# A change to a kernel

A Trainium2 kernel in raw Bass. Each change is traced through the code before it is run; then its result is given, and at the end why.

## The inputs

From the reference program:

~~~python
kernel_name = 'mk_early_fusion_d1_tok_img768_r4_c3cc66'
~~~

The reference program's inputs, by name, type and shape:

~~~text
x: float32 [8, 3, 512, 192]
txt: float32 [8, 32, 192]
L0_tok_freq_bands: float32 [6]
L0_tok_W: float32 [192, 6912]
L0_attn_w_qkv: float32 [12, 3, 192, 64]
L0_attn_w_o: float32 [768, 192]
L0_ffn_phi: float32 [4, 256, 192]
L0_ffn_w1: float32 [4, 192, 768]
L0_ffn_b1: float32 [4, 768]
L0_ffn_w2: float32 [4, 768, 192]
L0_ffn_b2: float32 [4, 192]
~~~

## The kernel

This version passes the check below. Parts that the changes do not touch are left out, as marked.

~~~python
from contextlib import ExitStack
import concourse.bass as bass
from concourse import mybir
F32 = mybir.dt.float32
F32R = mybir.dt.float32r
ACT = mybir.ActivationFunctionType
ALU = mybir.AluOpType
AXX = mybir.AxisListType.X
AXXY = mybir.AxisListType.XY
P = 128
NB, NX, NT, D = 8, 512, 32, 192
N = NX + NT
TQ = [128, 128, 128, 128, 32]
NTILE = len(TQ)
HALF = N // 2
D1 = D - P
BANDS = 6
CH = 5
# ... lines 19 to 21 left out
TWO_PI = 6.2831845
HALF_PI = 1.5707963
NH, HD = 12, 64
NP = NH // 2
NE, NS, FH = 4, 256, 768
ES = NE * NS
NM = ES // P
FM = FH // P
class Tally:
    def __init__(self, sem, per):
        self.sem, self.per = sem, per
    def start(self, eng, ahead=0):
        if self.per > ahead:
            eng.sem_inc(self.sem, self.per - ahead)
    def wait(self, eng, it, k):
        eng.wait_ge(self.sem, it * self.per + (self.per + k))
def tok_phase(nc, sem, h, aps):
    x_d, w_d, f_d, txt_d = aps
    NU = CH * 3
# ... lines 41 to 44 left out
    with ExitStack() as ctx:
        def sb(name, shape, dt=F32):
            return ctx.enter_context(nc.sbuf_tensor(name, shape, dt))
# ... lines 48 to 51 left out
        whole = sb("tok_whole", [P, 2, NX])
# ... lines 53 to 57 left out
        w_in = sem("tok_w_in")
        f_in = sem("tok_f_in")
        txt_in = sem("tok_txt_in")
        const_ok = sem("tok_const_ok")
# ... lines 62 to 131 left out
        def _(act):
# ... lines 133 to 135 left out
            with act.Fori(0, NB) as b:
                for u in range(NU):
                    c, s = u // 3, u % SLOTS
                    feat_used.wait(act, b, u - SLOTS + 1)
                    if c < CH - 1:
# ... lines 141 to 144 left out
                        act.activation(feat[:, s, 1, :, :], absturn[:, s, :, :], ACT.Sin, bias=sc[:, 2:3],
                                       scale=-TWO_PI).then_inc(feat_ok.sem, 1)
                    else:
                        abs_ok.wait(act, b, u + 1)
                        act.activation(feat[:, s, 0, :, :], turn[:, s, :, :], ACT.Sin, bias=sc[:, 1:2],
                                       scale=sc[:, 0:1]).then_inc(feat_ok.sem, 1)
# ... lines 151 to 178 left out
def rows_of(h, batch, t, c0=0, c1=D):
    rows = h[0:TQ[t], bass.ds(batch * NTILE + t, 1), c0:c1]
    return rows.rearrange("p o d -> p (o d)")
class LayerNorm:
    def __init__(self, sem, name, h, hn, stats, mv, rstd):
        self.h, self.hn, self.stats, self.mv, self.rstd = h, hn, stats, mv, rstd
# ... lines 185 to 187 left out
        self.rstd_ok = Tally(sem(name + "_rstd"), 2)
        self.hn_ok = Tally(sem(name + "_hn"), NTILE)
        self.taken = sem(name + "_taken")
    def start(self, dve, ahead):
        for s in (self.stats_ok, self.mv_ok, self.hn_ok):
            s.start(dve, s.per if ahead else 0)
    def sums(self, dve, batch, t):
        dve.bn_stats(self.stats[0:TQ[t], t, :], rows_of(self.h, batch, t)).then_inc(self.stats_ok.sem, 1)
    def moments(self, dve, it, t):
        self.stats_ok.wait(dve, it, t + 1)
        take_wait(dve, self.taken)
        dve.bn_aggr(self.mv[0:TQ[t], t, :], self.stats[0:TQ[t], t, :]).then_inc(self.mv_ok.sem, 1)
    def scale(self, pool, it):
        self.mv_ok.wait(pool, it, NTILE)
        take_wait(pool, self.taken)
        pool.tensor_scalar(self.rstd[:, 0, :], self.mv[:, :, 1], EPS, None, ALU.add).then_inc(self.rstd_ok.sem, 1)
        self.rstd_ok.wait(pool, it, 1)
        pool.tensor_tensor(self.rstd[:, 1, :], self.rstd[:, 0, :], self.rstd[:, 2, :],
                           ALU.pow).then_inc(self.rstd_ok.sem, 1)
    def apply(self, dve, it, batch, t):
        self.rstd_ok.wait(dve, it, 2)
        for c0, c1, o in self.pieces:
            last = dve.tensor_scalar(self.hn[0:TQ[t], t, o:o + c1 - c0], rows_of(self.h, batch, t, c0, c1),
                                     self.mv[0:TQ[t], t, 0:1], self.rstd[0:TQ[t], 1, t:t + 1],
                                     ALU.subtract, ALU.mult)
        last.then_inc(self.hn_ok.sem, 1)
    def whole(self, dve, it, batch):
        for t in range(NTILE):
            self.sums(dve, batch, t)
        for t in range(NTILE):
            self.moments(dve, it, t)
        for t in range(NTILE):
            self.apply(dve, it, batch, t)
def ahead(it):
    return isinstance(it, int)
def take_wait(eng, taken):
    eng.sem_inc(taken, 1)
# ... lines 225 to 252 left out
def swapped(steps, first, second):
    out, at = [], None
    for s in steps:
# ... lines 256 to 258 left out
        else:
            out.append(s)
            at = len(out) - 1 if s[0] == second else None
    return out
def attn_phase(nc, sem, h, aps):
# ... lines 264 to 272 left out
    NSLOT, NBANK = len(slot_of), len(bank_of)
    with ExitStack() as ctx:
        def sb(name, shape, dt=F32):
            return ctx.enter_context(nc.sbuf_tensor(name, shape, dt))
        def ps(name, shape):
            return ctx.enter_context(nc.psum_tensor(name, shape, F32))
        ident = sb("at_ident", [P, P])
        hn = sb("at_hn", [P, NTILE, 2 * P])
# ... lines 281 to 283 left out
        x0h, x0l, x1s = (sb(n, [P, N], F32R) for n in ("at_x0h", "at_x0l", "at_x1s"))
        w0h, w0l, w1h = (sb(n, [P, W3], F32R) for n in ("at_w0h", "at_w0l", "at_w1h"))
# ... lines 286 to 290 left out
        q_s = sb("at_q_s", [P, 2, 2, N], F32R)
# ... lines 292 to 297 left out
        slots = [ps(f"at_slot{i}", [P, 2, 512]) for i in range(2)]
# ... lines 299 to 301 left out
        w_in = [sem(f"at_w_in{i}") for i in range(3)]
        ident_ok = sem("at_ident_ok")
        w_hi, w_lo, w_sent = sem("at_w_hi"), sem("at_w_lo"), sem("at_const")
        ln = LayerNorm(sem, "at_ln", h, hn, stats, mv, rstd)
# ... lines 306 to 309 left out
        tr_h, tr_l = Tally(sem("at_tr_h"), 2), Tally(sem("at_tr_l"), 2)
        v_h, v_l = Tally(sem("at_v_h"), NTILE), Tally(sem("at_v_l"), NTILE)
        proj_h, proj_l = Tally(sem("at_proj_h"), NH), Tally(sem("at_proj_l"), NH)
        stacked = [Tally(sem(f"at_stacked{i}"), NP // 2 * 128) for i in range(2)]
# ... lines 314 to 319 left out
        taken = sem("at_taken")
        pro_full = sem("at_pro_full")
# ... lines 322 to 326 left out
        def full_wait(eng, it, step):
            if ahead(it):
                eng.wait_ge(pro_full, PRO.index(step) + 1)
            else:
                slot_full.wait(eng, it, slot_of[step] + 1)
# ... lines 332 to 342 left out
        def wait_slot_free(eng, b, k):
# ... lines 344 to 346 left out
            unit = slot_users[(k - back) % NSLOT]
            kind = unit[0]
            tally, count = {
# ... lines 350 to 354 left out
            tally.wait(eng, b, count - (tally.per if k < back else 0))
        def wait_bank_free(eng, b, k):
            prev = (k - 2) % NBANK
            unit = list(bank_of)[prev]
            if unit[0] == "T":
                ptr_l.wait(eng, b, unit[1] * 6 + unit[2] + 1 - (ptr_l.per if k < 2 else 0))
            else:
                added.wait(eng, b, 2 * unit[1] + 2 - (added.per if k < 2 else 0))
        @block.sync
        def _(sp):
            stacked[0].start(sp, 128)
            stacked[1].start(sp)
            sp.dma_start(stage[:, 0:W3], w0_d).then_inc(w_in[0], 16)
            sp.dma_start(stage[:, W3:2 * W3], w1_d).then_inc(w_in[1], 16)
            sp.wait_ge(w_lo, 2)
            sp.dma_start(stage[:, 0:NH * D], wo_d).then_inc(w_in[2], 16)
            def stack(it, p):
                s = stacked[p % 2].sem
                a, z = slice(0, HD), slice(HD, P)
                proj_l.wait(sp, it, qk_index[("QK", p, 0)] + 1)
                for dst, src in ((q_s[a, p % 2, 0], qk_h[a, 0]), (q_s[z, p % 2, 0], q_l[a]),
                                 (q_s[z, p % 2, 1], qk_h[z, 0]), (q_s[a, p % 2, 1], q_l[z])):
                    sp.dma_start(dst.bitcast(F32), src.bitcast(F32)).then_inc(s, 16)
                proj_h.wait(sp, it, qk_index[("QK", p, 1)] + 1)
                for dst, src in ((k_s[a, p % 2, 0], qk_h[a, 1]), (k_s[z, p % 2, 0], qk_h[a, 1]),
                                 (k_s[z, p % 2, 1], qk_h[z, 1]), (k_s[a, p % 2, 1], qk_h[z, 1])):
                    sp.dma_start(dst.bitcast(F32), src.bitcast(F32)).then_inc(s, 16)
            stack(-1, 0)
# ... lines 383 to 388 stand in the diff
            pool.memset(ident[:, :], 0.0).then_inc(ident_ok, 1)
            pool.memset(rstd[:, :, :], -0.5).then_inc(ident_ok, 1)
            pool.memset(mv[:, :, :], 1.0).then_inc(ident_ok, 1)
            pool.memset(rowsum[:, :, :], 1.0).then_inc(ident_ok, 1)
            pool.wait_ge(ident_ok, 4)
            pool.affine_select(out=ident[:, :], in_=ident[:, :], compare_op=ALU.not_equal, fill=1.0, base=0,
                               pattern=[[-1, P]], channel_multiplier=1).then_inc(ident_ok, 1)
            ln.scale(pool, -1)
            with pool.Fori(0, NB) as b:
                ln.scale(pool, b)
        @block.scalar
        def _(act):
            for s in (v_h, exp_ok, ptr_h, out_h):
                s.start(act)
            tr_h.start(act, 2)
            proj_h.start(act, 2)
            act.wait_ge(w_in[0], 16)
            act.activation(w0h[:, :], stage[:, 0:W3], ACT.Copy).then_inc(w_hi, 1)
            act.wait_ge(w_in[1], 16)
            act.activation(w1h[:, :], stage[:, W3:2 * W3], ACT.Copy).then_inc(w_hi, 1)
            act.wait_ge(w_in[2], 16)
            act.activation(woh[:, :, :].rearrange("p h d -> p (h d)"), stage[:, 0:NH * D],
                           ACT.Copy).then_inc(w_hi, 1)
            act.wait_ge(ident_ok, 5)
            act.wait_ge(w_lo, 3)
            def run(order, b):
                for step in order:
                    kind = step[0]
                    if kind == "TR":
                        full_wait(act, b, step)
                        src = slots[slot_of[step] % 2][:, :, :].rearrange("p a n -> p (a n)")[:, 0:N]
                        act.activation((x1s if step[1] else x0h)[:, :], src, ACT.Copy).then_inc(tr_h.sem, 1)
                    elif kind == "V":
                        t = step[1]
                        v_full.wait(act, b, t + 1)
                        for a in range(2):
                            src = v_halves(t)[a][0:TQ[t], 0:6 * HD].rearrange("p (h n) -> p h n", n=HD)
                            last = act.activation(v_s[0:TQ[t], t, 6 * a:6 * a + 6, 0:HD], src, ACT.Copy)
                        last.then_inc(v_h.sem, 1)
                    elif kind == "QK":
                        p, m = step[1:]
                        full_wait(act, b, step)
                        if not ahead(b):
                            stacked[pair_before(p) % 2].wait(act, b, stack_count(pair_before(p)))
                        act.activation(qk_h[:, m, :].rearrange("p (a n) -> p a n", a=2), slot_view(slot_of[step], P, HALF),
                                       ACT.Copy, scale=(0.125 if m == 0 else 1.0)).then_inc(proj_h.sem, 1)
# ... lines 435 to 447 left out
                    elif kind == "PV" and step[2] == NTILE - 1:
                        o_full.wait(act, b, step[1] + 1)
                        act.activation(o_h[:, :].rearrange("p (a n) -> p a n", a=2), o_ps[:, :, 0:HALF],
                                       ACT.Copy).then_inc(out_h.sem, 1)
# ... lines 452 to 455 left out
        def _(dve):
# ... lines 457 to 461 left out
            dve.wait_ge(w_hi, 1)
            dve.tensor_tensor(w0l[:, :], stage[:, 0:W3], w0h[:, :].bitcast(F32), ALU.subtract).then_inc(w_lo, 1)
            dve.wait_ge(w_hi, 2)
            dve.tensor_tensor(w1l[:, :], stage[0:D1, W3:2 * W3], w1h[0:D1, :].bitcast(F32),
                              ALU.subtract).then_inc(w_lo, 1)
            dve.wait_ge(w_hi, 3)
            dve.tensor_tensor(wol[:, :, :].rearrange("p h d -> p (h d)"), stage[:, 0:NH * D],
                              woh[:, :, :].rearrange("p h d -> p (h d)").bitcast(F32),
                              ALU.subtract).then_inc(w_lo, 1)
            dve.wait_ge(ident_ok, 5)
            def run(order, b):
                for step in order:
                    kind = step[0]
                    if kind in ("LS", "LM", "LA"):
                        following = (b + 1) % NB
# ... lines 477 to 482 left out
                    if kind == "TR":
                        m = step[1]
                        src = slots[slot_of[step] % 2][:, :, :].rearrange("p a n -> p (a n)")
                        tr_h.wait(dve, b, m + 1)
                        if m == 0:
                            dve.tensor_tensor(x0l[:, :], src[:, 0:N], x0h[:, :].bitcast(F32),
                                              ALU.subtract).then_inc(tr_l.sem, 1)
                        else:
                            dve.tensor_tensor(x1s[D1:P, :], src[D1:P, 0:N], x1s[D1:P, :].bitcast(F32),
                                              ALU.subtract).then_inc(tr_l.sem, 1)
                    elif kind == "V":
                        t = step[1]
                        v_h.wait(dve, b, t + 1)
                        for a in range(2):
                            src = v_halves(t)[a][0:TQ[t], 0:6 * HD].rearrange("p (h n) -> p h n", n=HD)
# ... lines 498 to 501 left out
                    elif kind == "QK":
                        p, m = step[1:]
                        proj_h.wait(dve, b, qk_index[step] + 1)
                        low = (k_l[:, p % 2, :] if m else q_l[:, :]).rearrange("p (a n) -> p a n", a=2)
                        dve.scalar_tensor_tensor(low, slot_view(slot_of[step], P, HALF), (1.0 if m else 0.125),
                                                 qk_h[:, m, :].rearrange("p (a n) -> p a n", a=2).bitcast(F32),
                                                 ALU.mult, ALU.subtract).then_inc(proj_l.sem, 1)
                    elif kind == "S":
                        n, i = step[1:]
                        tq = TQ[i]
                        full_wait(dve, b, step)
# ... lines 513 to 524 left out
                    elif kind == "PV" and step[2] == NTILE - 1:
                        out_h.wait(dve, b, step[1] + 1)
                        dve.tensor_tensor(o_l[:, :].rearrange("p (a n) -> p a n", a=2), o_ps[:, :, 0:HALF],
                                          o_h[:, :].rearrange("p (a n) -> p a n", a=2).bitcast(F32),
                                          ALU.subtract).then_inc(out_l.sem, 1)
                    elif kind == "Y":
# ... lines 531 to 533 left out
                        full_wait(dve, b, step)
                        for t, tq in enumerate(TQ):
                            if t < 4:
                                src = slots[slot_of[step] % 2][0:tq, t // 2, (t % 2) * D:(t % 2 + 1) * D]
                            else:
                                bank_full.wait(dve, b, bank_of[step] + 1)
                                src = banks[bank_of[step] % 2][0:tq, 0:D]
                            row = rows_of(h, b, t)
# ... lines 542 to 549 left out
        def _(pe):
            for s in (slot_full, bank_full, o_full, v_full):
                s.start(pe)
            pe.wait_ge(w_lo, 3)
            pe.wait_ge(ident_ok, 5)
            def run(order, b):
                for step in order:
                    kind = step[0]
                    done = slot_full.sem if not ahead(b) else pro_full
                    if step in slot_of:
                        slot = slots[slot_of[step] % 2]
                        if not ahead(b):
                            wait_slot_free(pe, b, slot_of[step])
                        elif PRO.index(step) == 1:
                            tr_l.wait(pe, b, 1)
                        elif PRO.index(step) == 3:
                            proj_l.wait(pe, b, qk_index[step])
                    if kind == "TR":
                        m = step[1]
                        ln.hn_ok.wait(pe, b, NTILE)
                        take_wait(pe, taken)
                        flat = slot[:, :, :].rearrange("p a n -> p (a n)")
# ... lines 572 to 575 left out
                    elif kind == "V":
                        t = step[1]
                        if t == 0:
                            tr_l.wait(pe, b, 0)
# ... lines 580 to 585 left out
                        rows = slice(t * P, t * P + TQ[t])
                        for a in range(2):
                            cols = slice(2 * NH * HD + a * 6 * HD, 2 * NH * HD + (a + 1) * 6 * HD)
# ... lines 589 to 595 left out
                    elif kind == "QK":
                        p, m = step[1:]
                        if p == 0:
                            tr_l.wait(pe, b, 2)
                        cols = slice(m * NH * HD + p * P, m * NH * HD + (p + 1) * P)
                        for a in range(2):
                            rows = slice(a * HALF, (a + 1) * HALF)
# ... lines 603 to 608 left out
                    elif kind == "S":
                        n, i = step[1:]
                        tq, par, e = TQ[i], n // 2 % 2, n % 2
                        if i == 0 and e == 0:
                            stacked[par].wait(pe, b, stack_count(n // 2))
# ... lines 614 to 622 left out
                    elif kind == "T":
# ... lines 624 to 629 left out
                        take_wait(pe, taken)
# ... lines 631 to 641 left out
                    elif kind == "PV":
# ... lines 643 to 648 left out
                        for a in range(2):
                            q = slice(a * HALF, (a + 1) * HALF)
# ... lines 651 to 654 left out
                        if t == NTILE - 1:
                            last.then_inc(o_full.sem, 1)
                    elif kind == "Y":
                        n = step[1]
                        out_l.wait(pe, b, n + 1)
                        for t, tq in enumerate(TQ):
                            if t < 4:
                                dst = slot[0:tq, t // 2, (t % 2) * D:(t % 2 + 1) * D]
                            else:
                                wait_bank_free(pe, b, bank_of[step])
                                dst = banks[bank_of[step] % 2][0:tq, 0:D]
                            rows = slice(t * P, t * P + tq)
                            for j, (lhs, rhs) in enumerate(((o_h, woh), (o_l, woh), (o_h, wol))):
                                last = pe.matmul(dst, lhs[:, rows], rhs[:, n, :], start=(j == 0), stop=(j == 2))
                            if t == 3:
                                last.then_inc(done, 1)
                        last.then_inc(bank_full.sem, 1)
# ... lines 672 to 718 stand in the diff
        rc_ok = Tally(sem("ff_rc_ok"), 1)
# ... lines 720 to 783 stand in the diff
            pool.memset(sumc[:, :], 1.0).then_inc(const_ok, 1)
# ... lines 785 to 805 stand in the diff
                        maxd.wait(act, b, m + 1)
                        act.activation(disp[:, m, :], slot(u)[:, 0:N], ACT.Exp, bias=nmd[:, m:m + 1],
                                       accum_out=sumd[:, m:m + 1]).then_inc(disp_exp.sem, 1)
                    elif kind == "DT":
# ... lines 810 to 815 stand in the diff
                        ms = range(4) if part == 0 else range(4, FM)
                        for m in ms:
                            last = act.activation(hid[:, e % 2, m, :], slot(u)[:, (m - ms[0]) * NS:(m - ms[0] + 1) * NS],
                                                  ACT.Gelu_apprx_tanh, bias=b1[:, e * FM + m:e * FM + m + 1])
# ... lines 820 to 862 stand in the diff
                        for st in range(2):
                            last = dve.tensor_tensor(y[:, 2 * e + st, :], slot(u)[:, st * D:(st + 1) * D],
                                                     b2[:, e, :], ALU.add)
                        last.then_inc(y_ok.sem, 1)
                    elif kind == "O":
                        t, tq = u[1], TQ[u[1]]
# ... lines 869 to 912 stand in the diff
                        for t, tq in enumerate(TQ):
                            last = pe.transpose(out[:, t * P:t * P + tq], comb[0:tq, t, u[1] * P:(u[1] + 1) * P],
# ... lines 915 to 943 stand in the diff
                        for st in range(2):
                            for m in range(FM):
                                last = pe.matmul(out[:, st * D:(st + 1) * D], hid[:, e % 2, m, st * P:(st + 1) * P],
                                                 w2[:, e, m, :], start=(m == 0), stop=(m == FM - 1))
# ... lines 948 to 956 stand in the diff
                        phi0_d, phi1_d, w1a_d, w1b_d, b1_d, w2_d, b2_d, out_d):
    with ExitStack() as ctx:
        def sem(name):
            return ctx.enter_context(nc.semaphore(name))
        h = ctx.enter_context(nc.sbuf_tensor("h", [P, NB * NTILE, D], F32))
        tok_phase(nc, sem, h, (x_d, wtok_d, f_d, txt_d))
        attn_phase(nc, sem, h, (w0_d, w1_d, wo_d))
        ffn_phase(nc, sem, h, (phi0_d, phi1_d, w1a_d, w1b_d, b1_d, w2_d, b2_d, out_d))
def laid_out(x, txt, freq, w_tok, w_qkv, w_o, phi, w1, b1, w2, b2):
    import numpy as np
    c = np.ascontiguousarray
    xt = x.reshape(NB, NX, 3 * D).transpose(0, 2, 1)
    full = (CH - 1) * P
    x_l = np.concatenate([xt[:, :full].reshape(NB, CH - 1, P, NX),
                          np.concatenate([xt[:, full:], xt[:, full:]], 1)[:, None]], 1)
    wt = w_tok.reshape(D, 3 * D, 2, BANDS).transpose(2, 3, 1, 0)
    units = [wt[kind, 2 * jp + jj, ch * P:(ch + 1) * P]
             for ch in range(CH - 1) for jp in range(3) for kind in range(2) for jj in range(2)]
    units += [np.concatenate([wt[0, j, full:], wt[1, j, full:]]) for j in range(BANDS)]
    qkv = w_qkv.transpose(2, 1, 0, 3).reshape(D, 3 * NH * HD)
    wo = w_o.reshape(NH, HD, D).transpose(1, 0, 2).reshape(HD, NH * D)
    phi_t = phi.reshape(ES, D).T
    w1_t = w1.transpose(1, 0, 2).reshape(D, NE * FH)
    return {
# ... lines 981 to 987 stand in the diff
    }
def kernel(x, txt, L0_tok_freq_bands, L0_tok_W, L0_attn_w_qkv, L0_attn_w_o, L0_ffn_phi, L0_ffn_w1,
           L0_ffn_b1, L0_ffn_w2, L0_ffn_b2):
    import numpy as np
    import concourse.bacc as bacc
    from concourse.bass_utils import run_bass_kernel_spmd
    given = [np.asarray(a) for a in (x, txt, L0_tok_freq_bands, L0_tok_W, L0_attn_w_qkv, L0_attn_w_o, L0_ffn_phi,
                                     L0_ffn_w1, L0_ffn_b1, L0_ffn_w2, L0_ffn_b2)]
    nc = bacc.Bacc("TRN2", target_bir_lowering=False, num_devices=1)
    arrays, args = {}, []
    for name, a in laid_out(*given).items():
        arrays[f"in_{name}_dram"] = a
        args.append(nc.dram_tensor(f"in_{name}_dram", a.shape, mybir.dt.from_np(a.dtype), kind="ExternalInput").ap())
    args.append(nc.dram_tensor("out_0_dram", (NB, N, D), F32, kind="ExternalOutput").ap())
    early_fusion_kernel(nc, *args)
    r = run_bass_kernel_spmd(nc, [arrays], core_ids=[0])
    return r.results[0]["out_0_dram"]
~~~

## The check

Each version is built for the chip and then run in the instruction-level simulator with its race detector on. The run must end, and the outputs must be finite and agree with the reference within bounds. A version can fail by a data race, a semaphore race, a deadlock, NaN or inf, wrong values, a read of memory that it has not written, or a refusal by the build. The simulator fills memory that was never written with NaN and refuses most reads of bytes that still belong to an earlier tile. The race detector takes semaphore waits and drains, with what follows from them, as order. Queue order serves between TensorE's matmuls and transposes, except in the row-tile case below; on another engine it does not order a compute instruction's write after an earlier compute instruction's read, whatever the distance. It also counts as data races, when nothing orders them, two engines on one PSUM bank and 32-partition quadrant, reads included; two matmuls from different row tiles of one tiling mode into one bank and quadrant; and two Pool instructions in which different Q7 cores both read or both write the same 16 partitions, the cores being counted from each operand's start partition. A wait on an engine's compute instruction covers its earlier compute instructions. Most reads of SBUF or PSUM bytes last written under another tensor's name are refused, padding included.

## Change 1, to the kernel above

~~~diff
--- before.py
+++ after.py
@@ -383,6 +383,7 @@
             with sp.Fori(0, NB) as b:
                 for p in [*range(1, NP), 0]:
                     stack(b, p)
+            sp.wait_ge(stacked[0].sem, (NB + 1) * stacked[0].per)
         @block.gpsimd
         def _(pool):
             ln.rstd_ok.start(pool, 2)
@@ -672,47 +673,62 @@
             run(PRO, -1)
             with pe.Fori(0, NB) as b:
                 run(steps, b)
+def ffn_order():
+    order = [("L", t) for t in range(NTILE)] + [("LT", m) for m in range(NM)]
+    order += [("CT", 0), ("CT", 1)] + [("DT", t) for t in range(NTILE)] + [("CT", m) for m in (2, 3, 4)]
+    order += [("SL", 0), ("SL", 1)] + [("CT", m) for m in (5, 6, 7)]
+    for e in range(NE):
+        order += [("H", e, 0), ("H", e, 1)] + ([("Y", e - 1)] if e else [])
+    return order + [("TR", 0), ("TR", 1), ("Y", NE - 1)] + [("O", t) for t in range(NTILE)]
 def ffn_phase(nc, sem, h, aps):
     phi0_d, phi1_d, w1a_d, w1b_d, b1_d, w2_d, b2_d, out_d = aps
-    order = [("TR", 0), ("TR", 1)] + [("L", t) for t in range(NTILE)] + [("LT", m) for m in range(NM)]
-    order += [("CT", m) for m in range(NM)] + [("DT", t) for t in range(NTILE)] + [("SL", 0), ("SL", 1)]
-    order += [("H", 0, 0), ("H", 0, 1)]
-    for e in range(1, NE):
-        order += [("H", e, 0), ("H", e, 1), ("Y", e - 1)]
-    order += [("Y", NE - 1)] + [("O", t) for t in range(NTILE)]
+    order = ffn_order()
     NU = len(order)
     at = {u: i for i, u in enumerate(order)}
-    NSLOTS = 4
+    place = {}
+    for u in order:
+        if u[0] == "CT" and u[1] < 2:
+            place[u] = 1 + u[1]
+        elif u[0] == "DT":
+            place[u] = (3, 0)[u[1] % 2]
+        else:
+            place[u] = (place[order[at[u] - 1]] + 1) % 4 if at[u] else 0
     with ExitStack() as ctx:
         def sb(name, shape, dt=F32):
             return ctx.enter_context(nc.sbuf_tensor(name, shape, dt))
         ident = sb("ff_ident", [P, P])
-        hn = sb("ff_hn", [P, NTILE, D])
+        hn = sb("ff_hn", [P, NTILE, 2 * P])
         stats = sb("ff_stats", [P, NTILE, 6])
         mv = sb("ff_mv", [P, NTILE, 2])
         rstd = sb("ff_rstd", [P, 3, NTILE])
-        phi0, phi1 = sb("ff_phi0", [P, ES]), sb("ff_phi1", [D1, ES])
-        w1a, w1b = sb("ff_w1a", [P, NE, FH]), sb("ff_w1b", [D1, NE, FH])
+        phi0h, phi0l, phi1s = (sb(n, [P, ES], F32R) for n in ("ff_phi0h", "ff_phi0l", "ff_phi1s"))
+        w0h, w0l, w1s = (sb(n, [P, NE, FH], F32R) for n in ("ff_w0h", "ff_w0l", "ff_w1s"))
+        x0h, x0l, x1h = (sb(n, [P, N], F32R) for n in ("ff_x0h", "ff_x0l", "ff_x1h"))
+        x1l = sb("ff_x1l", [D1, N], F32R)
+        s0h, s0l, s1h = (sb(n, [P, ES], F32R) for n in ("ff_s0h", "ff_s0l", "ff_s1h"))
+        s1l = sb("ff_s1l", [D1, ES], F32R)
         b1, b2 = sb("ff_b1", [P, NE * FM]), sb("ff_b2", [P, NE, D])
         w2 = sb("ff_w2", [P, NE, FM, D])
-        x0, x1 = sb("ff_x0", [P, N]), sb("ff_x1", [D1, N])
         logit = sb("ff_logit", [P, NTILE, ES])
         comb = sb("ff_comb", [P, NTILE, ES])
         disp = sb("ff_disp", [P, NM, N])
-        comb_t = sb("ff_comb_t", [P, NM, N])
-        s0, s1 = sb("ff_s0", [P, ES]), sb("ff_s1", [D1, ES])
         hid = sb("ff_hid", [P, 2, FM, NS])
         y = sb("ff_y", [P, NM, D])
-        fin = sb("ff_fin", [P, NTILE, D])
         nmc, sumc, rc = (sb(n, [P, NTILE]) for n in ("ff_nmc", "ff_sumc", "ff_rc"))
         nmd, sumd, rd = (sb(n, [P, NM]) for n in ("ff_nmd", "ff_sumd", "ff_rd"))
-        slots = [ctx.enter_context(nc.psum_tensor(f"ff_slot{i}", [P, 1024], F32)) for i in range(NSLOTS)]
-        w_in = sem("ff_w_in")
+        slots = [ctx.enter_context(nc.psum_tensor(f"ff_slot{i}", [P, 1024], F32)) for i in range(4)]
+        stage_a = logit[:, :, :].rearrange("p t n -> p (t n)")
+        stage_b = comb[:, :, :].rearrange("p t n -> p (t n)")
+        stage_phi0, stage_phi1 = stage_a[:, 0:ES], stage_a[:, ES:2 * ES]
+        stage_w0, stage_w1 = stage_a[:, 2 * ES:2 * ES + NE * FH], stage_b[:, 0:NE * FH]
+        phi_in, w1_in, w2_in, b_in = (sem(n) for n in ("ff_phi_in", "ff_w1_in", "ff_w2_in", "ff_b_in"))
+        w_hi, w_lo = sem("ff_w_hi"), sem("ff_w_lo")
         const_ok = sem("ff_const")
         taken = sem("ff_taken")
+        pro_full = sem("ff_pro_full")
         ln = LayerNorm(sem, "ff_ln", h, hn, stats, mv, rstd)
         full = Tally(sem("ff_full"), NU)
-        tr_out = Tally(sem("ff_tr_out"), 2)
+        tr_h, tr_l = Tally(sem("ff_tr_h"), 2), Tally(sem("ff_tr_l"), 2)
         maxc = Tally(sem("ff_maxc"), NTILE)
         logit_out = Tally(sem("ff_logit_out"), NTILE)
         comb_ok = Tally(sem("ff_comb_ok"), NTILE)
@@ -720,64 +736,81 @@
         maxd = Tally(sem("ff_maxd"), NM)
         disp_exp = Tally(sem("ff_disp_exp"), NM)
         rd_ok = Tally(sem("ff_rd_ok"), NM)
-        disp_ok = Tally(sem("ff_disp_ok"), NM)
+        even_ok, odd_ok = Tally(sem("ff_even_ok"), NM // 2), Tally(sem("ff_odd_ok"), NM // 2)
         ct_out = Tally(sem("ff_ct_out"), NM)
         dt_out = Tally(sem("ff_dt_out"), NTILE)
-        sl_out = Tally(sem("ff_sl_out"), 2)
+        sl_h, sl_l = Tally(sem("ff_sl_h"), 2), Tally(sem("ff_sl_l"), 2)
         hid_ok = Tally(sem("ff_hid_ok"), 2 * NE)
         y_ok = Tally(sem("ff_y_ok"), NE)
         fin_ok = Tally(sem("ff_fin_ok"), NTILE)
         sent = Tally(sem("ff_sent"), 32)
         block = ctx.enter_context(nc.Block())
-        def normalise(dve, b, m):
+        def inverse(dve, b, m):
             disp_exp.wait(dve, b, m + 1)
             dve.reciprocal(rd[:, m:m + 1], sumd[:, m:m + 1]).then_inc(rd_ok.sem, 1)
-            rd_ok.wait(dve, b, m + 1)
-            dve.tensor_scalar(disp[:, m, :], disp[:, m, :], rd[:, m:m + 1], None, ALU.mult).then_inc(disp_ok.sem, 1)
+        def normalise(eng, b, m):
+            rd_ok.wait(eng, b, m + 1)
+            take_wait(eng, ln.taken if m % 2 else taken)
+            eng.tensor_scalar(disp[:, m, :], disp[:, m, :], rd[:, m:m + 1], None,
+                              ALU.mult).then_inc((odd_ok if m % 2 else even_ok).sem, 1)
         def released(u):
             return {
-                "TR": lambda: (tr_out, u[1] + 1),
-                "L": lambda: (logit_out, u[1] + 1),
+                "TR": lambda: (tr_l, u[1] + 1),
+                "L": lambda: (comb_ok, u[1] + 1),
                 "LT": lambda: (disp_exp, u[1] + 1),
                 "CT": lambda: (ct_out, u[1] + 1),
                 "DT": lambda: (dt_out, u[1] + 1),
-                "SL": lambda: (sl_out, u[1] + 1),
+                "SL": lambda: (sl_l, u[1] + 1),
                 "H": lambda: (hid_ok, 2 * u[1] + u[2] + 1),
                 "Y": lambda: (y_ok, u[1] + 1),
                 "O": lambda: (fin_ok, u[1] + 1),
             }[u[0]]()
         def slot(u):
-            return slots[at[u] % NSLOTS]
-        def slot_free(eng, b, u):
+            return slots[place[u]]
+        def full_wait(eng, it, u):
+            if ahead(it):
+                eng.wait_ge(pro_full, u[1] + 1)
+            else:
+                full.wait(eng, it, at[u] + 1)
+        def slot_free(pe, b, u):
+            if ahead(b):
+                return
             k, back = at[u], 1
-            while (k - back) % NU % NSLOTS != k % NSLOTS:
+            while place[order[(k - back) % NU]] != place[u]:
                 back += 1
             unit = order[(k - back) % NU]
-            if (u[0], unit[0]) in (("L", "TR"), ("LT", "L"), ("SL", "DT"), ("H", "SL"), ("Y", "H"), ("O", "Y")):
+            if (u[0], unit[0]) in (("SL", "DT"), ("H", "SL"), ("Y", "H"), ("CT", "L")) or (
+                    unit == ("Y", NE - 1)):
                 return
             tally, count = released(unit)
-            tally.wait(eng, b, count - (tally.per if k < back else 0))
+            tally.wait(pe, b, count - (tally.per if k < back else 0))
+        def parts_of(e, m):
+            ms, ss = slice(m * P, (m + 1) * P), slice(e * NS, (e + 1) * NS)
+            return ((w0h[:, e, ms], s0h[:, ss]), (w0l[:, e, ms], s0h[:, ss]), (w0h[:, e, ms], s0l[:, ss]),
+                    (w1s[:, e, ms], s1h[:, ss]), (w1s[0:D1, e, ms], s1l[:, ss]))
         @block.sync
         def _(sp):
+            sp.dma_start(stage_phi0, phi0_d).then_inc(phi_in, 16)
+            sp.dma_start(stage_phi1, phi1_d).then_inc(phi_in, 16)
+            sp.dma_start(stage_w0, w1a_d).then_inc(w1_in, 16)
+            sp.dma_start(stage_w1, w1b_d).then_inc(w1_in, 16)
+            sp.dma_start(b1[:, :], b1_d).then_inc(b_in, 16)
+            sp.dma_start(b2[:, :, :].rearrange("p e d -> p (e d)"), b2_d).then_inc(b_in, 16)
+            sp.dma_start(w2[:, :, :, :].rearrange("p e m d -> p (e m d)"), w2_d).then_inc(w2_in, 16)
             sent.start(sp)
-            for dst, src in ((phi0, phi0_d), (phi1, phi1_d), (w1a, w1a_d), (w1b, w1b_d), (b1, b1_d),
-                             (b2, b2_d), (w2, w2_d)):
-                flat = dst[:]
-                if len(dst.shape) == 3:
-                    flat = dst[:, :, :].rearrange("p a b -> p (a b)")
-                elif len(dst.shape) == 4:
-                    flat = dst[:, :, :, :].rearrange("p a b c -> p (a b c)")
-                sp.dma_start(flat, src).then_inc(w_in, 16)
             with sp.Fori(0, NB) as b:
                 main = out_d[bass.ds(b, 1), 0:NX, :].rearrange("o (t p) d -> p (o t) d", p=P)
                 tail = out_d[bass.ds(b, 1), NX:N, :].rearrange("o n d -> (o n) d")
+                rows = h[:, bass.ds(b * NTILE, NTILE - 1), :]
+                last = rows_of(h, b, NTILE - 1)
                 fin_ok.wait(sp, b, NTILE)
-                sp.dma_start(main, fin[:, 0:4, :]).then_inc(sent.sem, 16)
-                sp.dma_start(tail, fin[0:NT, 4, :]).then_inc(sent.sem, 16)
+                take_wait(sp, taken)
+                sp.dma_start(main, rows).then_inc(sent.sem, 16)
+                sp.dma_start(tail, last).then_inc(sent.sem, 16)
             sp.wait_ge(sent.sem, (NB + 1) * 32)
         @block.gpsimd
         def _(pool):
-            ln.rstd_ok.start(pool)
+            ln.rstd_ok.start(pool, 2)
             pool.memset(ident[:, :], 0.0).then_inc(const_ok, 1)
             pool.memset(rstd[:, :, :], -0.5).then_inc(const_ok, 1)
             pool.memset(mv[:, :, :], 1.0).then_inc(const_ok, 1)
@@ -785,21 +818,40 @@
             pool.wait_ge(const_ok, 4)
             pool.affine_select(out=ident[:, :], in_=ident[:, :], compare_op=ALU.not_equal, fill=1.0, base=0,
                                pattern=[[-1, P]], channel_multiplier=1).then_inc(const_ok, 1)
+            ln.scale(pool, -1)
+            odd_ok.start(pool)
             with pool.Fori(0, NB) as b:
+                for m in range(1, NM, 2):
+                    normalise(pool, b, m)
                 ln.scale(pool, b)
         @block.scalar
         def _(act):
-            for s in (comb_ok, disp_exp, dt_out, hid_ok):
+            for s in (logit_out, comb_ok, disp_exp, dt_out, sl_h, hid_ok):
                 s.start(act)
-            act.wait_ge(const_ok, 5)
-            act.wait_ge(w_in, 7 * 16)
+            tr_h.start(act, 2)
+            act.wait_ge(phi_in, 32)
+            act.activation(phi0h[:, :], stage_phi0, ACT.Copy).then_inc(w_hi, 1)
+            act.activation(phi1s[:, :], stage_phi1, ACT.Copy).then_inc(w_hi, 1)
+            act.wait_ge(w1_in, 32)
+            act.activation(w0h[:, :, :].rearrange("p e m -> p (e m)"), stage_w0, ACT.Copy).then_inc(w_hi, 1)
+            act.activation(w1s[:, :, :].rearrange("p e m -> p (e m)"), stage_w1, ACT.Copy).then_inc(w_hi, 1)
+            def high(b, u):
+                full_wait(act, b, u)
+                act.activation((x1h if u[1] else x0h)[:, :], slot(u)[:, 0:N], ACT.Copy).then_inc(tr_h.sem, 1)
+            high(-1, ("TR", 0))
+            high(-1, ("TR", 1))
+            act.wait_ge(w_lo, 4)
+            act.wait_ge(b_in, 32)
             with act.Fori(0, NB) as b:
                 for u in order:
                     kind = u[0]
-                    if kind == "L":
+                    if kind == "TR":
+                        high(b, u)
+                    elif kind == "L":
                         t, tq = u[1], TQ[u[1]]
-                        logit_out.wait(act, b, t + 1)
-                        act.activation(comb[0:tq, t, :], logit[0:tq, t, :], ACT.Exp, bias=nmc[0:tq, t:t + 1],
+                        maxc.wait(act, b, t + 1)
+                        act.activation(logit[0:tq, t, :], slot(u)[0:tq, :], ACT.Copy).then_inc(logit_out.sem, 1)
+                        act.activation(comb[0:tq, t, :], slot(u)[0:tq, :], ACT.Exp, bias=nmc[0:tq, t:t + 1],
                                        accum_out=sumc[0:tq, t:t + 1]).then_inc(comb_ok.sem, 1)
                     elif kind == "LT":
                         m = u[1]
@@ -810,6 +862,9 @@
                         t, tq = u[1], TQ[u[1]]
                         full.wait(act, b, at[u] + 1)
                         act.activation(logit[0:tq, t, :], slot(u)[0:tq, :], ACT.Copy).then_inc(dt_out.sem, 1)
+                    elif kind == "SL":
+                        full.wait(act, b, at[u] + 1)
+                        act.activation((s1h if u[1] else s0h)[:, :], slot(u)[:, :], ACT.Copy).then_inc(sl_h.sem, 1)
                     elif kind == "H":
                         e, part = u[1:]
                         full.wait(act, b, at[u] + 1)
@@ -820,43 +875,67 @@
                         last.then_inc(hid_ok.sem, 1)
         @block.vector
         def _(dve):
-            ln.start(dve, False)
-            for s in (tr_out, maxc, logit_out, rc_ok, maxd, rd_ok, disp_ok, ct_out,
-                      sl_out, y_ok, fin_ok):
+            ln.start(dve, True)
+            for s in (maxc, rc_ok, maxd, rd_ok, even_ok, ct_out, sl_l, y_ok, fin_ok):
                 s.start(dve)
+            tr_l.start(dve, 2)
             dve.wait_ge(const_ok, 5)
-            dve.wait_ge(w_in, 7 * 16)
+            ln.whole(dve, -1, 0)
+            dve.wait_ge(w_hi, 2)
+            dve.tensor_tensor(phi0l[:, :], stage_phi0, phi0h[:, :].bitcast(F32), ALU.subtract).then_inc(w_lo, 1)
+            dve.tensor_tensor(phi1s[D1:P, :], stage_phi1[D1:P], phi1s[D1:P, :].bitcast(F32),
+                              ALU.subtract).then_inc(w_lo, 1)
+            dve.wait_ge(w_hi, 4)
+            dve.tensor_tensor(w0l[:, :, :].rearrange("p e m -> p (e m)"), stage_w0,
+                              w0h[:, :, :].rearrange("p e m -> p (e m)").bitcast(F32), ALU.subtract).then_inc(w_lo, 1)
+            dve.tensor_tensor(w1s[D1:P, :, :].rearrange("p e m -> p (e m)"), stage_w1[D1:P],
+                              w1s[D1:P, :, :].rearrange("p e m -> p (e m)").bitcast(F32),
+                              ALU.subtract).then_inc(w_lo, 1)
+            def low(b, u):
+                dst, hi = ((x0l, x0h), (x1l, x1h))[u[1]]
+                rows = dst.shape[0]
+                tr_h.wait(dve, b, u[1] + 1)
+                dve.tensor_tensor(dst[:, :], slot(u)[0:rows, 0:N], hi[0:rows, :].bitcast(F32),
+                                  ALU.subtract).then_inc(tr_l.sem, 1)
+            low(-1, ("TR", 0))
+            low(-1, ("TR", 1))
+            dve.wait_ge(b_in, 32)
             with dve.Fori(0, NB) as b:
-                ln.whole(dve, b, b)
+                following = (b + 1) % NB
                 for u in order:
                     kind = u[0]
                     if kind == "TR":
-                        full.wait(dve, b, at[u] + 1)
-                        dst = x1[:, :] if u[1] else x0[:, :]
-                        dve.tensor_copy(dst, slot(u)[0:dst.shape[0], 0:N]).then_inc(tr_out.sem, 1)
+                        low(b, u)
                     elif kind == "L":
                         t, tq = u[1], TQ[u[1]]
                         full.wait(dve, b, at[u] + 1)
                         dve.tensor_reduce(nmc[0:tq, t:t + 1], slot(u)[0:tq, :], AXX, ALU.max,
                                           negate=True).then_inc(maxc.sem, 1)
-                        dve.tensor_copy(logit[0:tq, t, :], slot(u)[0:tq, :]).then_inc(logit_out.sem, 1)
                     elif kind == "LT":
                         m = u[1]
                         full.wait(dve, b, at[u] + 1)
                         dve.tensor_reduce(nmd[:, m:m + 1], slot(u)[:, 0:N], AXX, ALU.max,
                                           negate=True).then_inc(maxd.sem, 1)
-                        if m >= 1:
-                            normalise(dve, b, m - 1)
+                        for k in {NM - 1: (m - 2, m - 1, m)}.get(m, (m - 2,)):
+                            if k >= 0:
+                                inverse(dve, b, k)
+                            if k >= 0 and k % 2 == 0:
+                                normalise(dve, b, k)
                     elif kind == "CT":
                         m = u[1]
-                        if m == 0:
-                            normalise(dve, b, NM - 1)
+                        if m >= 2:
+                            full.wait(dve, b, at[u] + 1)
+                            dve.tensor_copy(disp[:, m, :], slot(u)[:, 0:N]).then_inc(ct_out.sem, 1)
+                    elif kind == "DT" and u[1] == NTILE - 1:
                         full.wait(dve, b, at[u] + 1)
-                        dve.tensor_copy(comb_t[:, m, :], slot(u)[:, 0:N]).then_inc(ct_out.sem, 1)
+                        for m in range(2):
+                            dve.tensor_copy(disp[:, m, :], slot(("CT", m))[:, 0:N]).then_inc(ct_out.sem, 1)
                     elif kind == "SL":
-                        full.wait(dve, b, at[u] + 1)
-                        dst = s1[:, :] if u[1] else s0[:, :]
-                        dve.tensor_copy(dst, slot(u)[0:dst.shape[0], :]).then_inc(sl_out.sem, 1)
+                        dst, hi = ((s0l, s0h), (s1l, s1h))[u[1]]
+                        rows = dst.shape[0]
+                        sl_h.wait(dve, b, u[1] + 1)
+                        dve.tensor_tensor(dst[:, :], slot(u)[0:rows, :], hi[0:rows, :].bitcast(F32),
+                                          ALU.subtract).then_inc(sl_l.sem, 1)
                     elif kind == "Y":
                         e = u[1]
                         full.wait(dve, b, at[u] + 1)
@@ -869,44 +948,74 @@
                         if t == 0:
                             comb_ok.wait(dve, b, NTILE)
                             dve.reciprocal(rc[:, :], sumc[:, :]).then_inc(rc_ok.sem, 1)
-                            sent.wait(dve, b, 0)
                             rc_ok.wait(dve, b, 1)
                         full.wait(dve, b, at[u] + 1)
                         row = rows_of(h, b, t)
-                        dve.scalar_tensor_tensor(fin[0:tq, t, :], slot(u)[0:tq, 0:D], rc[0:tq, t:t + 1], row,
+                        dve.scalar_tensor_tensor(row, slot(u)[0:tq, 0:D], rc[0:tq, t:t + 1], row,
                                                  ALU.mult, ALU.add).then_inc(fin_ok.sem, 1)
+                    elif kind == "H" and u[2] == 1 and u[1] < 3:
+                        for t in range(NTILE):
+                            if u[1] == 0:
+                                ln.sums(dve, following, t)
+                            elif u[1] == 1:
+                                ln.moments(dve, b, t)
+                            else:
+                                ln.apply(dve, b, following, t)
         @block.tensor
         def _(pe):
             full.start(pe)
             pe.wait_ge(const_ok, 5)
-            pe.wait_ge(w_in, 7 * 16)
+            def product(out, parts):
+                for i, (a, z) in enumerate(parts):
+                    last = pe.matmul(out, a, z, start=(i == 0), stop=(i == len(parts) - 1))
+                return last
+            def transposes(b, u):
+                m, out = u[1], slot(u)
+                ln.hn_ok.wait(pe, b, NTILE)
+                take_wait(pe, taken)
+                for t, tq in enumerate(TQ):
+                    last = pe.transpose(out[:, t * P:t * P + tq], hn[0:tq, t, m * P:(m + 1) * P], ident[0:tq, 0:tq])
+                return last
+            def logit_transposes(u, tiles):
+                for t in tiles:
+                    last = pe.transpose(slot(u)[:, t * P:t * P + TQ[t]], logit[0:TQ[t], t, u[1] * P:(u[1] + 1) * P],
+                                        ident[0:TQ[t], 0:TQ[t]])
+                return last
+            for m in range(2):
+                transposes(-1, ("TR", m)).then_inc(pro_full, 1)
+            pe.wait_ge(w_lo, 4)
+            pe.wait_ge(w2_in, 16)
             with pe.Fori(0, NB) as b:
                 for u in order:
                     kind = u[0]
+                    out = slot(u)
                     slot_free(pe, b, u)
-                    out = slot(u)
                     if kind == "TR":
-                        m = u[1]
-                        ln.hn_ok.wait(pe, b, NTILE)
-                        take_wait(pe, taken)
-                        for t, tq in enumerate(TQ):
-                            w = P if m == 0 else D1
-                            last = pe.transpose(out[0:w, t * P:t * P + tq], hn[0:tq, t, m * P:m * P + w],
-                                                ident[0:tq, 0:tq])
+                        last = transposes(b, u)
                     elif kind == "L":
                         t, tq = u[1], TQ[u[1]]
-                        tr_out.wait(pe, b, 2)
+                        ts = slice(t * P, t * P + tq)
+                        tr_h.wait(pe, b, 0)
+                        tr_l.wait(pe, b, 0)
                         for a in range(2):
-                            cols = slice(a * 512, (a + 1) * 512)
-                            pe.matmul(out[0:tq, cols], x0[:, t * P:t * P + tq], phi0[:, cols], start=True, stop=False)
-                            last = pe.matmul(out[0:tq, cols], x1[:, t * P:t * P + tq], phi1[:, cols],
-                                             start=False, stop=True)
+                            cs = slice(a * 512, (a + 1) * 512)
+                            last = product(out[0:tq, cs], (
+                                (x0h[:, ts], phi0h[:, cs]), (x0h[:, ts], phi0l[:, cs]), (x0l[:, ts], phi0h[:, cs]),
+                                (x1h[:, ts], phi1s[:, cs]), (x1l[:, ts], phi1s[0:D1, cs])))
+                    elif kind == "LT" and u[1] > 1:
+                        last = logit_transposes(u, range(NTILE))
+                    elif kind == "LT" and u[1] == 0:
+                        logit_out.wait(pe, b, NTILE - 1)
+                        take_wait(pe, taken)
+                        logit_transposes(u, range(NTILE - 1))
+                        continue
                     elif kind == "LT":
+                        take_wait(pe, taken)
+                        logit_transposes(u, range(NTILE - 1))
                         logit_out.wait(pe, b, NTILE)
                         take_wait(pe, taken)
-                        for t, tq in enumerate(TQ):
-                            last = pe.transpose(out[:, t * P:t * P + tq], logit[0:tq, t, u[1] * P:(u[1] + 1) * P],
-                                                ident[0:tq, 0:tq])
+                        logit_transposes(("LT", 0), [NTILE - 1]).then_inc(full.sem, 1)
+                        last = logit_transposes(u, [NTILE - 1])
                     elif kind == "CT":
                         comb_ok.wait(pe, b, NTILE)
                         take_wait(pe, taken)
@@ -915,29 +1024,26 @@
                                                 ident[0:tq, 0:tq])
                     elif kind == "DT":
                         t, tq = u[1], TQ[u[1]]
-                        disp_ok.wait(pe, b, NM)
-                        take_wait(pe, taken)
                         for m in range(NM):
+                            if t == 0:
+                                (odd_ok if m % 2 else even_ok).wait(pe, b, m // 2 + 1)
+                            if m == 0 or t == 0:
+                                take_wait(pe, taken)
                             last = pe.transpose(out[0:tq, m * P:(m + 1) * P], disp[:, m, t * P:t * P + tq],
                                                 ident[:, :])
                     elif kind == "SL":
-                        w = D1 if u[1] else P
                         dt_out.wait(pe, b, NTILE)
                         for a in range(2):
                             cols = slice(a * 512, (a + 1) * 512)
                             for t, tq in enumerate(TQ):
-                                last = pe.matmul(out[0:w, cols], hn[0:tq, t, u[1] * P:u[1] * P + w],
+                                last = pe.matmul(out[:, cols], hn[0:tq, t, u[1] * P:(u[1] + 1) * P],
                                                  logit[0:tq, t, cols], start=(t == 0), stop=(t == NTILE - 1))
                     elif kind == "H":
                         e, part = u[1:]
-                        sl_out.wait(pe, b, 2)
+                        sl_l.wait(pe, b, 2)
                         ms = range(4) if part == 0 else range(4, FM)
                         for m in ms:
-                            dst = out[:, (m - ms[0]) * NS:(m - ms[0] + 1) * NS]
-                            pe.matmul(dst, w1a[:, e, m * P:(m + 1) * P], s0[:, e * NS:(e + 1) * NS],
-                                      start=True, stop=False)
-                            last = pe.matmul(dst, w1b[:, e, m * P:(m + 1) * P], s1[:, e * NS:(e + 1) * NS],
-                                             start=False, stop=True)
+                            last = product(out[:, (m - ms[0]) * NS:(m - ms[0] + 1) * NS], parts_of(e, m))
                     elif kind == "Y":
                         e = u[1]
                         hid_ok.wait(pe, b, 2 * e + 2)
@@ -948,9 +1054,12 @@
                     elif kind == "O":
                         t, tq = u[1], TQ[u[1]]
                         ct_out.wait(pe, b, NM)
-                        y_ok.wait(pe, b, NE)
+                        if t > 0:
+                            y_ok.wait(pe, b, NE)
                         for m in range(NM):
-                            last = pe.matmul(out[0:tq, 0:D], comb_t[:, m, t * P:t * P + tq], y[:, m, :],
+                            if t == 0 and m == NM - 2:
+                                y_ok.wait(pe, b, NE)
+                            last = pe.matmul(out[0:tq, 0:D], disp[:, m, t * P:t * P + tq], y[:, m, :],
                                              start=(m == 0), stop=(m == NM - 1))
                     last.then_inc(full.sem, 1)
 def early_fusion_kernel(nc, x_d, txt_d, f_d, wtok_d, w0_d, w1_d, wo_d,
@@ -981,7 +1090,8 @@
         "x": c(x_l), "txt": c(txt), "freq": c(np.broadcast_to(freq, (P, BANDS))),
         "w_tok": c(np.stack(units, 1).reshape(P, NKU * D)),
         "w_qkv0": c(qkv[:P]), "w_qkv1": c(np.concatenate([qkv[P:], qkv[P:]])), "w_o": c(np.concatenate([wo, wo])),
-        "phi0": c(phi_t[:P]), "phi1": c(phi_t[P:]), "w1a": c(w1_t[:P]), "w1b": c(w1_t[P:]),
+        "phi0": c(phi_t[:P]), "phi1": c(np.concatenate([phi_t[P:], phi_t[P:]])),
+        "w1a": c(w1_t[:P]), "w1b": c(np.concatenate([w1_t[P:], w1_t[P:]])),
         "b1": c(b1.reshape(NE * FM, P).T),
         "w2": c(w2.reshape(NE, FM, P, D).transpose(2, 0, 1, 3).reshape(P, NE * FM * D)),
         "b2": c(np.broadcast_to(b2.reshape(1, NE * D), (P, NE * D))),
~~~

### Trace

1. Hunks in order.
- attn sync: adds `sp.wait_ge(stacked[0].sem, (NB + 1) * stacked[0].per)`.
- `ffn_order`/`place`: new unit order, TR near the end, new map to four PSUM slots.
- Buffers: `hn` widened to 256, hi/lo F32R weights, `x*`, `s*`; `comb_t`, `fin` removed; weights staged in `logit`/`comb`; new semaphores.
- Tallies `tr_h/tr_l`, `even_ok/odd_ok`, `sl_h/sl_l`; `inverse`/`normalise` split; `released`, `slot_free` changed.
- sync: weight DMAs on four semaphores; output sent from `h`.
- pool: LayerNorm ahead, odd `normalise`.
- act: hi copies, L copy and Exp from PSUM, SL hi.
- dve: lo parts, CT into `disp`, result into `h`, next LayerNorm under H units.
- pe: five-part products, split LT0/LT1, finer waits.
- host: `phi1`, `w1b` doubled.

2. Attn wait. `stacked[0].per` = 3·128 = 384. Start adds 256, `stack(-1, 0)` adds 128, each trip p = 2, 4, 0 adds 384. The total is 9·384, which is exactly the waited value, so it is reached.

3. Placement. L0..4 → 0,1,2,3,0. LT0..7 → 1,2,3,0,1,2,3,0. CT0, CT1 → 1, 2. DT0..4 → 3,0,3,0,3. CT2..4 → 0,1,2. SL0, SL1 → 3, 0. CT5..7 → 1,2,3. H00 0, H01 1, H10 2, H11 3, Y0 0, H20 1, H21 2, Y1 3, H30 0, H31 1, Y2 2, TR0 3, TR1 0, Y3 1, O0..4 → 2,3,0,1,2. NU = 43.

4. `slot_free`, predecessor by predecessor.
- L0 follows O2, L1 O3, L2 O4, L3 O1: `fin_ok` of the previous trip; on trip 0 the value is at most 5, given by `start`. The prologue readers of slots 3 and 0 are covered by `tr_l.wait(pe, b, 0)`, value 2.
- L4 and LT0..2, LT3 follow L units: `comb_ok`, which is the later ACT read, itself behind `maxc`.
- CT0, CT1, DT0, DT1 follow LT4..7: `disp_exp`.
- CT2 follows DT3 (`dt_out` 4); CT3, CT4 wait `ct_out` 1, 2. The DVE copies of CT0, CT1 need only `full` of DT4, which PE has passed, so no cycle forms.
- SL0 after DT4 is skipped, closed by `dt_out.wait(pe, b, NTILE)`. SL1 waits `ct_out` 3.
- H00 after SL1 is skipped, closed by `sl_l.wait(pe, b, 2)`. CT7 waits `sl_l` 1.
- Y0..Y3 follow H00, H11, H21, H31 (counts 1, 4, 6, 8); `hid_ok.wait(pe, b, 2 * e + 2)` gives 2, 4, 6, 8.
- O3 after Y3 is skipped, closed by `y_ok.wait(pe, b, NE)`.
- TR0 waits `y_ok` 2, TR1 `hid_ok` 7; O1, O2 wait `tr_l` 1, 2.
`ct_out` rises in order m = 0..7, matching `released`.

5. Two engines on one slot. For L, DVE reduces first and ACT starts after `maxc`. LT is chained through `maxd`, TR through `tr_h`, SL through `sl_h`. For LT0, `continue` skips the final increment, and the increment comes on the tile-4 transpose inside LT1; count `at+1` = 6 still means LT0 is complete. LT1 waits `comb_ok` 3 and `logit_out` 5, which ACT reaches without LT0. No bank is shared unordered.

6. `disp` reuse. DVE's copy into `disp[:, 0..1]` waits `full` of DT4, after every DT read of `disp`. CT2 onward come later still. The earlier writers `normalise` on Pool and DVE are covered through `odd_ok`/`even_ok` waits at DT0 (m//2+1 = 1..4). The next trip's Exp into `disp` follows LT on PE, which follows the O matmuls, reaching ACT through `full` and `maxd`. Inverse order: LT2..6 give k = 0..4, LT7 gives 5, 6, 7; eight increments in order.

7. Staging. `stage_a` uses 2·1024 + 3072 = 5120 columns, exactly `logit`'s 5·1024. ACT's first write to `logit` or `comb` follows `act.wait_ge(w_lo, 4)`, after DVE's reads. Each of `phi_in`, `w1_in`, `b_in` is waited at its full 32. `w_hi` 2 and 4 come from ACT in order.

8. LayerNorm. Does `sums` of trip b overwrite `stats` before earlier moments read it? The earlier `apply` waited `rstd_ok`, which followed `mv_ok` 5, so it is ordered. `moments` rewrites `mv` read by the earlier `apply`: PE waited `hn_ok` at TR, and DVE waits later `full` values. `apply` overwrites `hn` read by SL: DVE waited `sl_h` 2, behind SL1's `full`. Pool rewrites `rstd` after `mv_ok`, which follows those same waits. On trip 7, `following` = 0 reads batch 0's finished rows, which the DMA only reads. `hn` columns 192..255 depend on `self.pieces`, whose lines are left out; attn's `hn` already has width 2·P with `x1s[D1:P]` used as a duplicate, consistent with `phi1s` rows.

9. Space, bytes per partition. `h` 30720; `ident` 512; `hn` 5120; phi 3·4096 = 12288; w 3·12288 = 36864; x 4·2176 = 8704; s 4·4096 = 16384; `b1` 96, `b2` 3072; `w2` 4·6·192·4 = 18432; `logit`, `comb` 40960; `disp` 17408; `hid` 12288; `y` 6144; small tensors 120+40+60+60+96 = 376. The sum is 209368. The Trainium skill's page "SBUF — State Buffer" gives about 208 KiB, 212992 bytes, leaving roughly 3.6 KB for alignment. It fits.

10. Pool `normalise`: `tensor_scalar(disp[:, m, :], disp[:, m, :], rd[:, m:m + 1])`, SBUF only, all from partition 0, so each core keeps its partitions. Neighbours on Pool touch other `m` or `rstd`. `rd[:, m]` is rewritten next trip after a chain through `odd_ok`, PE and `full`. Pool's four normalises need `rd_ok` 8, reached at LT7, before `mv_ok` at H11; no cycle.

11. ACT neighbours at L: Copy and Exp both read the slot, write different tensors. `logit` is rewritten at DT after PE's LT reads (`full` of DT), and at the next L after SL reads. `nmc` rewritten next trip: DVE waited `comb_ok` 5 at O0. `sumc` rewrite follows the reciprocal through `maxc`. `x0h` rewrite at TR: PE's L reads precede `full` of TR; DVE's earlier `low` is covered by `tr_l` then `full`. `s0h` likewise through `sl_l`.

12. In-place O. `row` is read by `apply` a trip earlier, ordered through `hn_ok` and `full`. For batch 0 the prologue's `hn_ok` serves. The removed `sent.wait` guarded `fin` only; `h` rows are written once.

13. Operands and arithmetic. `phi1s[D1:P]` and `stage_phi1[D1:P]` both start at partition 64. With x1 duplicated, `x1h·phi1s` gives hi·hi + hi·lo, and the K = 64 matmul adds lo·hi. That matmul is a 64-row tile after 128-row ones into one bank: a different tiling mode, and every K = 64 matmul in `ffn_phase` starts at row 0. H packs four groups per slot, each finished before the next `start`. O0 waits `y_ok` 4 at m = 6; m ≤ 5 needs `y_ok` 3, given by its slot wait on Y2.

14. Weighing. No printed line leaves an unordered pair, and space fits narrowly. The riskiest new accesses are DVE's copies into `disp`, closed by `full.wait(dve, b, at[u] + 1)` at DT4, and O0's early reads of `y`, closed by `slot_free` on Y2. The forecast is a pass.

Verdict before the run: it passes the check (chance of passing: 66 in 100).

### Result

The version passed the check.

## Why change 1 passed

A near version failed with a data race:

~~~text
RaceCondition: Single-core race (core 0)
WRITE(ff_b1) without proper synchronization with prior op WRITE(at_q_s) that updates at_stacked0 to 3344, but this WRITE only waited on at_stacked0 >= 3328. Both are SDMA packets (numbered per (queue, engine) ring, over the whole run, in the order their producers registered them): prior is packets on HWDGE queue of SP (qSPDynamicHW) engines 0,1,2,3,4,5,6,7,8,9,10,11,12,13,14,15 (#430 on engine 0); current is packets on HWDGE queue of SP (qSPDynamicHW) engines 0,1,2,3,4,5,6,7,8,9,10,11,12,13,14,15 (#442 on engine 0): the two DMAs spray these bytes over their engines differently (or the simulato [cut]
[cut]
~~~

From that version to this one (the hunks that bear on the fault; 7 others are left out):

~~~diff
--- before.py
+++ after.py
@@ -384,4 +384,5 @@
                 for p in [*range(1, NP), 0]:
                     stack(b, p)
+            sp.wait_ge(stacked[0].sem, (NB + 1) * stacked[0].per)
         @block.gpsimd
         def _(pool):
~~~

The weakest place is the hand-over from `attn_phase` to `ffn_phase`. The last trip's `stack(b, p)` with p = 0 refills `q_s` and `k_s` for a batch that never runs, so no engine consumes its eight DMAs. PE's waits stop at 3328 = 256 + 128 + 7·384 + 256. The message shows `ff_b1` placed on the bytes of `at_q_s`: the `b1` load raced the first leftover write, counted to 3344 = 3328 + 16. Both DMAs come from SP. The Trainium skill's page "DMA: Bandwidth & Descriptors" states the deciding rule: one queue does not order a DMA after an earlier one's write, and the wait to use is for the earlier one's full completion count. The message agrees with it.

`sp.wait_ge(stacked[0].sem, (NB + 1) * stacked[0].per)` waits for 9·384 = 3456 = 3328 + 8·16 before SP issues any ffn load.

The leftover DMAs also stand in the earlier kernel, with no printed wait on them. Its ffn buffer list differed, so a different placement likely protected them; addresses are not printed. This version without the wait alone is not run. On the chip a late `q_s` write could overwrite `b1`; the simulator pass does not settle chip behaviour.

The trace in hindsight. The forecast was right, but the riskiest place was misnamed. Step 2 found the deciding line and counted its 9·384 correctly, yet tested only whether it is reached, not that it keeps ffn loads off `at_q_s`; step 14 ranked `disp` and `y` first.

Step 3's "NU = 43" is false: the order has 5 + 8 + 2 + 5 + 3 + 2 + 3 + 8 + 3 + 2 + 1 + 5 = 47 units. Its slot numbers hold, and no later step uses 43. Step 13's "H packs four groups per slot" holds only for part 0; part 1 packs two, m = 4 and 5. Step 12's "`h` rows are written once" holds within `ffn_phase`, which is all its argument needs.

Step 8 rested on the left-out `self.pieces`; step 9 on an approximate SBUF limit (sum 209368 recounts). The pass settles both, and the 64-row matmul doubt, for the simulator.

To carry over. When a change alters a later phase's SBUF buffers or first DMA loads, list the earlier phase's last-trip prefetch DMAs that nobody consumes, and check that the issuing engine is ordered after their full semaphore count, as by its own wait, before its first load that may land on their bytes; sharing a queue does not order a load after their writes.
